# A change to a kernel

A Trainium2 kernel in raw Bass. Each change is traced through the code before it is run; then its result is given, and at the end why.

## The inputs

The reference program's inputs, by name, type and shape:

~~~text
x: float32 [8, 256, 128]
ctx_1024: float32 [8, 64, 128]
mask_1x1xSxS2_fk1: float32 [1, 1, 256, 64]
mask_BxSxS2_bk1: bool [8, 256, 64]
L0_xattn_wq: float32 [128, 128]
L0_xattn_bq: float32 [128]
L0_xattn_wk: float32 [128, 128]
L0_xattn_bk: float32 [128]
L0_xattn_wv: float32 [128, 128]
L0_xattn_bv: float32 [128]
L0_xattn_wo: float32 [128, 128]
L0_xattn_bo: float32 [128]
L0_ffn_n1_w: float32 [128]
L0_ffn_n2_w: float32 [128]
L0_ffn_wq: float32 [128, 128]
L0_ffn_wk: float32 [128, 128]
L0_ffn_wv: float32 [128, 128]
L0_ffn_wo: float32 [128, 128]
L0_ffn_qn_w: float32 [8]
L0_ffn_kn_w: float32 [8]
L0_ffn_gate_w: float32 [4, 128]
L0_ffn_e0_up: float32 [256, 128]
L0_ffn_e0_down: float32 [128, 256]
L0_ffn_e1_w1: float32 [256, 128]
L0_ffn_e1_w2: float32 [256, 128]
L0_ffn_e1_down: float32 [128, 256]
L0_ffn_e2_l1: float32 [256, 128]
L0_ffn_e2_l2: float32 [256, 256]
L0_ffn_e2_l3: float32 [256, 256]
L0_ffn_e2_l4: float32 [128, 256]
L0_ffn_e3_down: float32 [128, 128]
L0_ffn_e3_up: float32 [256, 128]
L0_ffn_e3_out: float32 [128, 256]
L1_xattn_wq: float32 [16, 128, 64]
L1_xattn_bq: float32 [16, 64]
L1_xattn_wk: float32 [16, 128, 64]
L1_xattn_bk: float32 [16, 64]
L1_xattn_wv: float32 [16, 128, 64]
L1_xattn_bv: float32 [16, 64]
L1_xattn_wo: float32 [1024, 128]
L1_xattn_bo: float32 [128]
L1_ffn_gate_w: float32 [128, 8]
L1_ffn_w1: float32 [8, 128, 512]
L1_ffn_w3: float32 [8, 128, 512]
L1_ffn_w2: float32 [8, 512, 128]
L2_xattn_Wq: float32 [128, 128]
L2_xattn_bq: float32 [128]
L2_xattn_Wk: float32 [128, 128]
L2_xattn_bk: float32 [128]
L2_xattn_Wv: float32 [128, 128]
L2_xattn_bv: float32 [128]
L2_xattn_Wo: float32 [128, 128]
L2_xattn_bo: float32 [128]
L2_ffn_Wg: float32 [8, 128]
L2_ffn_W1: float32 [8, 256, 128]
L2_ffn_W2: float32 [8, 256, 128]
L2_ffn_W3: float32 [8, 128, 256]
L3_xattn_w_cq: float32 [128]
L3_xattn_b_cq: float32 []
L3_xattn_w_c: float32 [128]
L3_xattn_b_c: float32 []
L3_xattn_w_q: float32 [128]
L3_xattn_b_q: float32 []
L3_xattn_W_l: float32 [128, 512]
L3_xattn_b_l: float32 [128]
L3_ffn_gate_w: float32 [64, 128]
L3_ffn_gate_bias: float32 [64]
L3_ffn_eg_w: float32 [64, 64, 128]
L3_ffn_eu_w: float32 [64, 64, 128]
L3_ffn_ed_w: float32 [64, 128, 64]
L3_ffn_sg_w: float32 [128, 128]
L3_ffn_su_w: float32 [128, 128]
L3_ffn_sd_w: float32 [128, 128]
~~~

## The kernel

This version passes the check below. Parts that the changes do not touch are left out, as marked.

~~~python
from contextlib import ExitStack
import concourse.bass as bass
from concourse import mybir
F32 = mybir.dt.float32
F32R = mybir.dt.float32r
BF16 = mybir.dt.bfloat16
U8 = mybir.dt.uint8
ALU = mybir.AluOpType
ACT = mybir.ActivationFunctionType
X = mybir.AxisListType.X
P = 128
B, S, D = 8, 256, 128
KEYS = 64
TILES = B * S // P
TPB = S // P
HEADS = 16
HD = D // HEADS
GROUP = 4
GROUPS = TILES // GROUP
BIG = 1.0e30
EPS_LN, EPS_RMS = 1.0e-5, 1.1920929e-07
KEEP = 32
def wait(eng, sem, value):
    if not isinstance(value, int) or value > 0:
        eng.wait_ge(sem, value)
def ds(i, n):
    return bass.ds(i * n, n)
# ... lines 28 to 30 left out
    def sb(self, name, shape, dt=F32):
        return self.stack.enter_context(self.nc.sbuf_tensor(self.tag + name, shape, dt))
    def ps(self, name, cols=512):
        return self.stack.enter_context(self.nc.psum_tensor(self.tag + name, [P, cols], F32))
    def sem(self, name):
        handle = self.stack.enter_context(self.nc.semaphore(self.tag + name))
        if self.tag:
            SPENT.append(handle.num)
        return handle
# ... lines 40 to 52 left out
def normalise(nc, tag, src, ident, root, out_T, center=True, second=None, out_natural=None, channel_scale=1.0,
# ... lines 54 to 56 left out
    with ExitStack() as stack:
# ... lines 58 to 65 left out
        ps_t = [m.ps(f"ps_t{i}") for i in range(2)]
        E = gate_w.shape[1] if gate_w is not None else 0
# ... lines 68 to 198 left out
HG = 4
ROWS = 3 * HG * HD
SUBSETS = HEADS // HG
PAIR = TPB * P
NA = 8 * HD + 8
def keep_busy(nc, bank, ones, times):
    for _ in range(times):
# ... lines 206 to 226 left out
        for row, part in ((0, 0), (32, 0 if out is self.q else 1), (64, 1 if out is self.q else 0)):
# ... lines 228 to 234 left out
def open_small(nc, tag, x, ident, root, zT, w, st, ctx2T, groupmask, takes, loads=None, arrived=None, ident_loaded=None,
               first=None):
# ... lines 237 to 244 left out
        ps_t = [m.ps(f"ps_t{i}") for i in range(2)]
# ... lines 246 to 254 left out
        cols = lambda g: slice(g * 512, (g + 1) * 512)
# ... lines 256 to 447 left out
def attend_small(nc, tag, x, w, st, ident, ident_r, groupmask, scale, ones_b, mask=None, loads=None):
    RING = 3
# ... lines 450 to 452 left out
        mx = [m.sb(f"mx{i}", [P, TPB, HEADS]) for i in range(2)]
        pT = [m.sb(f"pT{i}", [P, 8, PAIR]) for i in range(2)]
        rden = [m.sb(f"rden{i}", [P, 2, 8]) for i in range(2)]
        on = [m.sb(f"on{i}", [P, D]) for i in range(2)]
        onT = [m.sb(f"onT{i}", [P, P]) for i in range(2)]
        ps_s = [m.ps(f"ps_s{i}") for i in range(2)]
        ps_t = [m.ps(f"ps_t{i}") for i in range(RING)]
        ps_o = m.ps("ps_o")
# ... lines 461 to 467 left out
        cols = lambda b: slice(b * PAIR, (b + 1) * PAIR)
# ... lines 469 to 536 left out
            def project(n):
                pe.wait_ge(onT_ready, n + 1)
                nc.tensor.matmul(ps_w[:, 0:P], onT[n % 2][:, :], w["wo"][:, :], start=True, stop=True)\
                    .then_inc(w_done, 1)
# ... lines 541 to 643 left out
            def add(n):
                dve.wait_ge(w_done, n + 1)
                dve.wait_ge(bias_added, n + 1)
                nc.vector.tensor_tensor(x[:, n, :], x[:, n, :], ps_w[:, 0:P], ALU.add).then_inc(x_done, 1)
# ... lines 648 to 686 left out
def attend_wide(nc, tag, x, w, zT, kT_all, vT_all, ident, neg, ident_b, loads=None):
    scale = 0.125
    with ExitStack() as stack:
# ... lines 690 to 695 left out
        mx = [m.sb(f"mx{i}", [P, HEADS]) for i in range(2)]
        den = [m.sb(f"den{i}", [P, HEADS]) for i in range(2)]
        pT = [m.sb(f"pT{i}", [P, 8, P]) for i in range(2)]
        ps_q = m.ps("ps_q", 1024)
        ps_s = m.ps("ps_s", 1024)
        ps_t = m.ps("ps_t", 1024)
        ps_v = m.ps("ps_v", 512)
        ps_o = m.ps("ps_o", 512)
# ... lines 704 to 809 left out
        def _(dve):
            def step(t, r, b):
# ... lines 812 to 833 left out
                if live(t, 4):
                    dve.wait_ge(o_done, t - 3)
                    dve.wait_ge(bias_added, t - 3)
                    row = x[:, bass.ds(t - 4, 1), :].rearrange("p a b -> p (a b)")
                    nc.vector.tensor_tensor(row, row, ps_o[:, 0:D], ALU.add).then_inc(x_done, 1)
            rotate(dve, step)
def project_self(nc, tag, w, zT, ident, q_all, k_all, v_all, eps_tile):
    HALF = TILES // 2
    with ExitStack() as stack:
# ... lines 843 to 848 left out
        ps_t = {n: [m.ps(f"ps_{n}{i}") for i in range(2)] for n in "qk"}
# ... lines 850 to 854 left out
        flat = lambda half: ms[:, half.start:half.stop, :].rearrange("p a b -> p (a b)")
# ... lines 856 to 858 left out
        def _(pe):
            def project(t):
                if t >= 2:
                    pe.wait_ge(ms_ready, t - 1)
                nc.tensor.matmul(ps_p[t % 2][:, 0:3 * D], zT[:, t * P:(t + 1) * P], w["wqkv"][:, :],
                                 start=True, stop=True).then_inc(p_done, 1)
# ... lines 865 to 882 left out
        def _(act):
# ... lines 884 to 893 left out
            def high(t):
# ... lines 895 to 923 left out
        def _(dve):
# ... lines 925 to 932 left out
            def low(t):
                dve.wait_ge(high_ready, t + 1)
                for n in "qk":
                    r = low_rows[n]
                    part = out_of[n][r, t, :, :].rearrange("p g c -> p (g c)")
# ... lines 938 to 949 left out
def attend_self(nc, tag, x2, w, q_all, k_all, v_all, ident, groupmask, causal, ident_b):
    scale = float(HD) ** -0.5
    NA = 8 * HD + 8
    CH = 12
    with ExitStack() as stack:
        m = Memory(nc, stack, tag)
        qs = [m.sb(f"qs{i}", [ROWS, HEADS // HG, P], F32R) for i in range(2)]
        keys = m.sb("keys", [ROWS, TPB, HEADS // HG, P])
# ... lines 958 to 960 left out
        mx = [m.sb(f"mx{i}", [P, 4]) for i in range(2)]
        pT = [m.sb(f"pT{i}", [P, 4, P]) for i in range(2)]
        rden = m.sb("rden", [P, 2, 8])
        on = m.sb("on", [P, D])
        onT = m.sb("onT", [P, P])
        ps_s = [m.ps(f"ps_s{i}") for i in range(2)]
        ps_t = [m.ps(f"ps_t{i}") for i in range(2)]
        ps_o = [m.ps(f"ps_o{i}") for i in range(2)]
# ... lines 969 to 1019 left out
        def _(pool):
            def fill(b):
# ... lines 1022 to 1030 left out
                for kb in range(2):
                    out = vaug[kb][:, :, :].rearrange("p a (h c) -> p (a h) c", c=NA + HD)[:, :, 0:HD]
                    src = v_all[:, bass.ds(b * 2 + kb, 1), :].rearrange("p a (h d) -> p (a h) d", d=HD)
# ... lines 1034 to 1039 left out
        def _(pe):
            def step(n, r, b):
                if alive(n, 0):
# ... lines 1043 to 1050 left out
                    if r < 4:
                        keys = kbd[:, 4 * r:4 * r + 4, 0:P]
                        out3 = out[:, :].rearrange("p (h k) -> p h k", k=P)
                        diag, heads = out3, 4
                    else:
                        keys = kbd[:, 2 * (r - 4):2 * (r - 4) + 2, :]
# ... lines 1057 to 1094 left out
        def _(act):
            def step(n, r, b):
                if alive(n, 2):
                    act.wait_ge(t_done, n - 1)
                    wait(act, pv_done, n - 3)
                    nc.scalar.activation(pT[r % 2][:, :, :].rearrange("p a b -> p (a b)"), ps_t[r % 2][:, :],
                                         ACT.Copy).then_inc(pT_ready, 1)
                if alive(n, 0):
                    act.wait_ge(sub_done, n + 1)
                    nc.scalar.activation(sm[r % 3][:, :], sm[r % 3][:, :], ACT.Exp, scale=scale).then_inc(p_ready, 1)
                if found := finishing(TURN, r, b):
# ... lines 1106 to 1108 left out
                    nc.scalar.activation(onT[:, :], ps_w[:, 0:P], ACT.Copy).then_inc(onT_ready, 1)
            rotate_chunks(act, step, 8)
        @block.vector
        def _(dve):
# ... lines 1113 to 1115 left out
            for kb in range(2):
                ones = vaug[kb][:, :, 0:8 * (NA + 1)].rearrange("p a (h c) -> p a h c", c=NA + 1)
# ... lines 1118 to 1123 left out
            def step(n, r, b):
                if alive(n, 0):
                    heads = 4 if r < 4 else 2
                    dve.wait_ge(s_done, n + 1)
# ... lines 1128 to 1131 left out
                    nc.vector.tensor_tensor(sm[r % 3][:, :].rearrange("p (h k) -> p h k", h=heads), s3,
                                            mx[r % 2][:, 0:heads].unsqueeze(2).broadcast_to([P, heads, 512 // heads]),
                                            ALU.subtract).then_inc(sub_done, 1)
                if found := finishing(NORMALISE, r, b):
# ... lines 1136 to 1140 left out
                    dve.drain()
                    nc.vector.tensor_tensor(on[:, :].rearrange("p (a h d) -> p a h d", a=2, d=HD),
                                            halves[:, :, 0:8 * HD].rearrange("p a (h d) -> p a h d", d=HD),
                                            rden[:, :, :].unsqueeze(3).broadcast_to([P, 2, 8, HD]), ALU.mult)\
                        .then_inc(on_ready, 1)
                if found := finishing(ADD, r, b):
                    par, tile = found
                    dve.wait_ge(w_done, tile + 1)
# ... lines 1149 to 1309 stand in the diff
    rest, key = m.sb("g_rest", sh), m.sb("g_key", sh)
    mx, s1, s2 = m.sb("g_mx", [P, TILES]), m.sb("g_s1", [P, TILES]), m.sb("g_s2", [P, TILES])
    wide = lambda t: t[:, :].unsqueeze(2).broadcast_to(sh)
    ranks = rank[:, 0:E].unsqueeze(1).broadcast_to(sh)
    def first_of_max(values, out):
        nc.vector.tensor_reduce(mx[:, :], values, X, ALU.max)
        dve.drain()
        nc.vector.tensor_tensor(key[:, :, :], values, wide(mx), ALU.is_equal)
# ... lines 1318 to 1325 left out
    nc.vector.tensor_tensor(e[:, :, :], L[:, :, :], wide(mx), ALU.subtract).then_inc(dve_sem, 1)
# ... lines 1327 to 1346 left out
    last = nc.vector.tensor_tensor(G[:, :, :], sel[:, :, :], wide(s2), ALU.mult)
# ... lines 1348 to 1350 left out
class StreamedExperts:
    NAMES = ("w1", "w3", "w2")
    def __init__(self, nc, m, zero, E, NF, w1, w3, w2):
        self.nc, self.zero, self.E, self.NF, self.src = nc, zero, E, NF, (w1, w3, w2)
        slots = lambda n, dt: [m.sb(f"{n}_{i}", [P, NF * P], dt) for i in range(2)]
        self.raw = {n: slots(n, F32) for n in self.NAMES}
        self.high = {n: slots(n + "h", F32R) for n in self.NAMES}
        self.low = {n: slots(n + "l", F32R) for n in self.NAMES}
        self.loaded = [m.sem(f"w_loaded{i}") for i in range(2)]
        self.low_made = m.sem("low_made")
    def load(self, sp, p, e):
        for name, src in zip(self.NAMES, self.src):
            sp.dma_start(self.raw[name][e][:, :], src[bass.ds(p * 2 + e, 1)].rearrange("a p n -> p (a n)"))\
                .then_inc(self.loaded[e], 16)
    def split_step(self, pool, e, i):
        name = self.NAMES[i % 3]
        raw, high, low = (w[name][e][:, :] for w in (self.raw, self.high, self.low))
# ... lines 1368 to 1372 left out
        last = self.nc.gpsimd.tensor_tensor(low, raw, high, ALU.subtract)
# ... lines 1374 to 1387 left out
def experts_gated(nc, tag, x, z, L, rank, weights, ident, gates_dram, room, then_load=None):
    E, NF = weights.E, weights.NF
    U = 2 * GROUPS * NF
    K = 2 * GROUPS
    RING = 4
# ... lines 1393 to 1402 left out
    with ExitStack() as stack:
# ... lines 1404 to 1413 left out
        ps_a = [m.ps(f"ps_a{i}") for i in range(2)]
        ps_b = [m.ps(f"ps_b{i}") for i in range(2)]
        ps_y = [m.ps(f"ps_y{i}") for i in range(2)]
        ps_t = [m.ps(f"ps_t{i}") for i in range(2)]
# ... lines 1418 to 1431 left out
        def _(sp):
            def fetch_gate(p, k):
                src = gates_dram[bass.ds(p * 2 + k // GROUPS, 1), k % GROUPS * 512:(k % GROUPS + 1) * 512]
# ... lines 1435 to 1456 left out
            def add(p, k):
                pool.wait_ge(scale_done, p * K + k + 1)
                cols = slice(k % GROUPS * 512, (k % GROUPS + 1) * 512)
                nc.gpsimd.tensor_tensor(room[:, cols], room[:, cols], scaled[k % 2][:, :], ALU.add).then_inc(summed, 1)
# ... lines 1461 to 1533 left out
        def _(act):
# ... lines 1535 to 1544 left out
            def high(p, u):
# ... lines 1546 to 1598 left out
BATCH = 3
# ... lines 1600 to 1603 left out
class SortedWeights:
    RAW = 4
    def __init__(self, nc, m, NF, w1, w3, w2):
        self.nc, self.NF, self.src = nc, NF, (w1, w3, w2)
        self.F = NF * P
        self.span = 2 * self.F
        self.raw = [m.sb(f"raw{i}", [P, 3 * self.F]) for i in range(self.RAW)]
        self.high, self.low, self.down = (m.sb(n, [P, SORT_E * self.span], F32R) for n in ("high", "low", "down"))
        self.loaded = [m.sem(f"loaded{i}") for i in range(self.RAW)]
        self.high_made, self.low_made = m.sem("high_made"), m.sem("low_made")
    def load(self, sp, e):
        for i, src in enumerate(self.src):
# ... lines 1616 to 1624 left out
    def views(self, e):
        raw = self.raw[e % self.RAW]
        cols = slice(e * self.span, (e + 1) * self.span)
# ... lines 1628 to 1630 left out
    def make_high(self, act, e):
        up, down, high, _, down_high, _ = self.views(e)
        act.wait_ge(self.loaded[e % self.RAW], 48 * (e // self.RAW + 1))
        self.nc.scalar.activation(high, up, ACT.Copy)
        self.nc.scalar.activation(down_high, down, ACT.Copy).then_inc(self.high_made, 1)
    def make_low(self, dve, e):
        up, down, high, low, down_high, down_low = self.views(e)
        dve.wait_ge(self.high_made, e + 1)
        self.nc.vector.tensor_tensor(low, up, high, ALU.subtract)
        self.nc.vector.tensor_tensor(down_low, down, down_high, ALU.subtract).then_inc(self.low_made, 1)
def experts_sorted(nc, tag, x, L, rank, sort, weights, ident, rows, drams, prefilled, signals, then_load=None):
    NF, F = weights.NF, weights.F
    E = SORT_E
    CELLS = TILES * E
# ... lines 1645 to 1647 left out
    with ExitStack() as stack:
        m = Memory(nc, stack, tag)
        sh = [P, TILES, E]
        first, second, rest, key, place = (m.sb(n, sh) for n in ("first", "second", "rest", "key", "place"))
        chosen = m.sb("chosen", sh, BF16)
        mx1, mx2, top, share1, share2 = (m.sb(n, [P, TILES]) for n in ("mx1", "mx2", "top", "share1", "share2"))
# ... lines 1654 to 1667 left out
        part = [m.sb(f"part{i}", [P, D]) for i in range(2)]
# ... lines 1669 to 1683 left out
        ps_r, ps_c = ps_z[:, 0:CELLS], ps_y[:, 0:CELLS]
# ... lines 1685 to 1696 left out
        def _(sp):
# ... lines 1698 to 1707 left out
            for g in range(GROUPS):
                for k in range(PICKS):
                    first_row = k * B * S + g * GROUP * P
                    src = y_dram[first_row:first_row + GROUP * P, :].rearrange("(t p) d -> p t d", p=P)
# ... lines 1712 to 1743 left out
        def _(pe):
            pe.wait_ge(chosen_ready, 1)
            cells = chosen[:, :, :].rearrange("p t e -> p (t e)")
            nc.tensor.matmul(ps_c, sort["ones"], cells, start=True, stop=True)
            nc.tensor.matmul(ps_r, sort["upper"], cells, start=True, stop=False, skip_group_check=True)
            for t in range(1, TILES):
                last = nc.tensor.matmul(ps_r[:, t * E:], sort["ones"], cells[:, 0:CELLS - t * E], start=False,
                                        stop=t == TILES - 1, skip_group_check=True)
# ... lines 1752 to 1779 left out
            def down(j, off):
# ... lines 1781 to 1783 left out
                for f in range(NF):
                    hh, hl = (t[j % 2][:, f * P:(f + 1) * P] for t in (h_high, h_low))
                    both, one = (weights.down[:, bass.ds(off + f * 2 * D, n)] for n in (2 * D, D))
# ... lines 1787 to 1841 left out
        def _(dve):
            wide = lambda t: t[:, :].unsqueeze(2).broadcast_to(sh)
# ... lines 1844 to 1937 left out
def experts_mixed(nc, tag, x, x2, w, zT, L, rank):
    HID = ("a0", "a1", "u0", "u1", "b0", "b1", "g0", "v0", "g1", "v1", "c0", "c1", "d0", "p0", "p1")
    ORDER = HID[:13] + ("y0", "p0", "p1", "y1", "y2", "y3")
    ACT_OPS = ("a0", "a1", "u0", "u1", "b0", "b1", "g0", "g1", "c0", "c1", "d0", "p0", "p1")
    NB = 5
# ... lines 1943 to 1946 left out
    with ExitStack() as stack:
# ... lines 1948 to 1957 left out
        bank = {n: ps_h[i % NB] for i, n in enumerate(HID)}
# ... lines 1959 to 2001 left out
        def _(act):
            act.wait_ge(logits_shifted, 1)
            e_flat = gate_exp[:, :, :].rearrange("p a b -> p (a b)")
            nc.scalar.activation(e_flat, e_flat, ACT.Exp).then_inc(gates_exp, 1)
# ... lines 2006 to 2013 left out
        def _(dve):
            top2_gates(nc, m, dve, gates_exp, logits_shifted, L, gate_exp, G, 4, rank, 1.0e-8)
            def group(g):
# ... lines 2017 to 2025 left out
                for e in range(4):
                    dve.wait_ge(down_done, g * 4 + e + 1)
                    for j in range(GROUP):
                        row = x2[:, bass.ds(g * GROUP + j, 1), KEEP:D].rearrange("p a b -> p (a b)")
                        last = nc.vector.scalar_tensor_tensor(
                            out=row, in0=ps_y[e % 2][:, j * D + KEEP:(j + 1) * D],
                            scalar=G[:, bass.ds(g * GROUP + j, 1), e], in1=row, op0=ALU.mult, op1=ALU.add)
                    last.then_inc(added, 1)
                    dve.drain()
            first_then_others(dve, group)
            nc.vector.tensor_tensor(x[:, :, :], x[:, :, :], x2[:, :, :], ALU.add)
class ManyExperts:
    PIECES = 4
# ... lines 2039 to 2067 stand in the diff
    BLOCKS = (E * W) // P + 1
    SHARED = BLOCKS - 1
    PAIRS = E // 2
    SLOTS = 4
    SENTINEL = 3.0e38
    turned_gates = room[0:E, :]
    with ExitStack() as stack:
        m = Memory(nc, stack, tag)
        s = [m.sb(f"s{i}", [P, 512]) for i in range(3)]
        h = [m.sb(f"h{i}", [P, 512]) for i in range(3)]
        h_parts = [[m.sb(f"h_{part}{i}", [P, 512], F32R) for part in ("high", "low")] for i in range(3)]
        y = m.sb("y", [P, 512])
        gate = [m.sb(f"gate{i}", [P, 512]) for i in range(SLOTS)]
# ... lines 2081 to 2087 stand in the diff
        ps_b = [m.ps(f"ps_b{i}") for i in range(3)]
        ps_g = m.ps("ps_g")
        ps_y = m.ps("ps_y")
        gate_loaded = [m.sem(f"gate_loaded{i}") for i in range(SLOTS)]
        gates_stored = [m.sem(f"gates_stored{g}") for g in range(GROUPS)]
        (scores_ready, gates_ready, gates_turned, gates_out, a_done, b_done, s_ready, h_ready, g_ready, high_ready,
         low_ready, down_done, y_out, y_turned, added) = (m.sem(n) for n in (
             "scores_ready", "gates_ready", "gates_turned", "gates_out", "a_done", "b_done", "s_ready", "h_ready",
# ... lines 2096 to 2114 left out
        def _(sp):
            def fetch(g, pair):
                for e in range(2):
                    src = gates_dram[2 * pair + e:2 * pair + e + 1, ds(g, 512)].partition_broadcast(W)
                    sp.dma_start(gate[pair % SLOTS][e * W:(e + 1) * W, :], src).then_inc(gate_loaded[pair % SLOTS], 16)
            def group(g):
                for pair in range(PAIRS):
                    if pair >= SLOTS or not isinstance(g, int):
                        sp.wait_ge(g_ready, g * PAIRS + pair - SLOTS + 1)
# ... lines 2124 to 2131 left out
        def _(pe):
# ... lines 2133 to 2140 left out
            def step(n, c, g):
                if alive(n, 0):
# ... lines 2143 to 2146 left out
                    for bank, w, done in ((ps_a, weights.gate, a_done), (ps_b, weights.up, b_done)):
                        three_passes(nc, bank[c % 3][:, :], [part[:, cols] for part in w], rhs).then_inc(done, 1)
# ... lines 2149 to 2165 left out
        def _(act):
# ... lines 2167 to 2185 left out
            def high(n, c, g, lag):
# ... lines 2187 to 2206 left out
        def _(dve):
            flat = lambda a: a.rearrange("p a b -> p (a b)")
# ... lines 2209 to 2244 left out
            def step(n, c, g):
                if alive(n, 0):
                    dve.wait_ge(s_ready, n + 1)
                    dve.wait_ge(b_done, n + 1)
# ... lines 2249 to 2251 left out
                if alive(n, 1):
                    k, _ = of(c, g, 1)
                    dve.wait_ge(high_ready, n)
                    nc.vector.tensor_tensor(h_parts[k % 3][1][:, :], h[k % 3][:, :], h_parts[k % 3][0][:, :],
                                            ALU.subtract).then_inc(low_ready, 1)
# ... lines 2257 to 2264 left out
def arrive(nc, sem, value):
    with nc.Block() as block:
        @block.sync
        def _(sp):
            sp.wait_ge(sem, value)
def build(nc, A, out):
    with ExitStack() as top:
        m = Memory(nc, top)
        x = m.sb("x", [P, TILES, D])
        zT = m.sb("zT", [P, TILES * P])
        ident = m.sb("ident", [P, P])
# ... lines 2276 to 2278 left out
        until = m.sb("until", [P, SORT_E, SORT_E])
        starts = m.sb("starts", [1, BLOCKS])
        blank = m.sb("blank", [P, ROW])
        prefilled = m.sem("prefilled")
        groupmask = m.sb("groupmask", [ROWS, HG])
        ones = m.sb("ones", [1, P])
        zero = m.sb("zero", [P, 1])
# ... lines 2286 to 2292 stand in the diff
        two_way = {n: m.sb("L3" + n, sh) for n, sh in (
            ("w_cq", [P, 1]), ("w_c", [P, 1]), ("w_q", [P, 1]), ("b_cq", [P, 1]), ("b_c", [P, 1]), ("b_q", [P, 1]),
            ("wl", [P, 4, D]), ("b_l", [P, D]))}
        gate1, gate2 = m.sb("gate1", [P, 8]), m.sb("gate2", [P, 8])
        gate3 = m.sb("gate3", [P, 64])
        bias3 = m.sb("bias3", [P, 64])
        x_loaded = [m.sem(f"x_loaded{g}") for g in range(GROUPS)]
        ident_loaded, soonest_loaded, first_loaded, soon_loaded, later_loaded = (m.sem(n) for n in (
            "ident_loaded", "soonest_loaded", "first_loaded", "soon_loaded", "later_loaded"))
        stored = m.sem("stored")
        sorted_dram = [nc.dram_tensor(f"sorted{i}", (BLOCKS * P, ROW), F32).ap() for i in range(1)]
        y_dram = [nc.dram_tensor(f"sorted_y{i}", (PICKS * B * S, D), F32).ap() for i in range(1)]
        drams = list(zip(sorted_dram, y_dram))
        signals = [(m.sem(f"scattered{i}"), [m.sem(f"y_stored{i}_{r}") for r in range(4)]) for i in range(1)]
# ... lines 2307 to 2309 left out
        gates_dram = nc.dram_tensor("gates_by_expert", (64, B * S), F32).ap()
# ... lines 2311 to 2343 left out
        ctx_rows = mf.sb("ctx_rows", [P, B * KEYS // P, D])
        whole = lambda tile: tile[tuple(slice(None) for _ in tile.shape)]
        soonest = [(ctx_rows, A["ctx"].rearrange("(t p) d -> p t d", p=P)), (small0["wk"], A["L0wk"]),
                   (small0["bk"], A["L0bk"]), (small0["wq"], A["L0wq"]), (small0["bq"], A["L0bq"])]
        first = [(t, A["L0" + k]) for k, t in small0.items() if k in ("wv", "bv")]
        first += [(takes, A["takes"]), (eye2, A["eye2"]), (mask0, A["mask0"].rearrange("(t p) k -> p t k", p=P)),
                  (groupmask, A["groupmask"]), (causal, A["causal"]), (upper, A["upper"]),
# ... lines 2351 to 2357 stand in the diff
        later += [(gate2, A["gate2"]), (gate3, A["gate3"]), (bias3, A["bias3"])]
        with nc.Block() as block:
            @block.sync
            def _(sp):
                for g in range(GROUPS):
                    tiles = slice(g * GROUP, (g + 1) * GROUP)
                    sp.dma_start(x[:, tiles, :], A["x"].rearrange("(t p) d -> p t d", p=P)[:, tiles, :])\
                        .then_inc(x_loaded[g], 16)
                    if g == 0:
                        sp.dma_start(ident[:, :], A["ident"]).then_inc(ident_loaded, 16)
            @block.scalar
            def _(act):
                for tile, src in soonest:
                    act.dma_start(tile[tuple(slice(None) for _ in tile.shape)], src).then_inc(soonest_loaded, 16)
# ... lines 2372 to 2381 left out
        def load(tiles, loaded, blanks=()):
            def program(sp):
                for tile, src in tiles:
                    sp.dma_start(whole(tile), src).then_inc(loaded, 16)
                for dram in blanks:
                    sp.dma_start(dram.rearrange("(b p) c -> p b c", p=P),
                                 blank[:, :].unsqueeze(1).broadcast_to([P, BLOCKS, ROW])).then_inc(prefilled, 16)
            return program
        idn = ident[:, :]
# ... lines 2391 to 2440 left out
        with ExitStack() as stack:
            mw = Memory(nc, stack, "w1_")
            weights = SortedWeights(nc, mw, 4, A["L1w1"], A["L1w3"], A["L1w2"])
# ... lines 2444 to 2455 left out
        many = ManyExperts(nc, m, 66 * 64, A["L3eg"], A["L3eu"], A["L3ed"])
        with ExitStack() as stack:
            mw = Memory(nc, stack, "w2_")
            weights = StreamedExperts(nc, mw, zero[:, 0:1], 8, 2, A["L2w1"], A["L2w3"], A["L2w2"])
            z = [mw.sb(n, [P, TILES * P], F32R) for n in ("z_high", "z_low")]
            normalise(nc, "n7_", x, idn, root_ln, zT, gate_w=gate2, logits=logits[8], then=ACT.Exp, parts=z,
                      loads=weights.first_loads, meanwhile=weights.first_splits)
            experts_gated(nc, "e2_", x, z, logits[8], rank, weights, idn, gates_dram, zT,
                          lambda sp: many.load_piece(sp, 0))
# ... lines 2465 to 2471 stand in the diff
        experts_many(nc, "e3_", x, z, logits[64], bias3[:, :], many, idn,
                     gates_dram, zT)
        finish()
def lay_out(i):
    import numpy as np
    c = lambda a: np.ascontiguousarray(a)
    rows = lambda v: c(np.broadcast_to(v.reshape(1, -1), (P, v.size)))
# ... lines 2479 to 2541 left out
~~~

## The check

Each version is built for the chip and then run in the instruction-level simulator with its race detector on. The run must end, and the outputs must be finite and agree with the reference within bounds. A version can fail by a data race, a semaphore race, a deadlock, NaN or inf, wrong values, a read of memory that it has not written, or a refusal by the build. The simulator fills memory that was never written with NaN and refuses most reads of bytes that still belong to an earlier tile.

## Change 1, to the kernel above

~~~diff
--- before.py
+++ after.py
@@ -1149,161 +1149,199 @@
                     row = x2[:, bass.ds(tile, 1), KEEP:D].rearrange("p a b -> p (a b)")
                     nc.vector.tensor_tensor(row, row, ps_w[:, P + KEEP:2 * P], ALU.add).then_inc(x_done, 1)
             rotate_chunks(dve, step, 8)
-def attend_two_way(nc, tag, x, w, zT, ctxT, ctx_nat, ident, ones, many):
+def attend_two_way(nc, tag, x, w, zT, ctxT, ctx2, ident, many):
+    PAIRS = B // 2
+    W = 2 * S
     with ExitStack() as stack:
         m = Memory(nc, stack, tag)
-        R = m.sb("R", [P, B * KEYS + KEYS])
-        qrow = m.sb("qrow", [P, B * KEYS])
+        many.second_room(m)
+        R = m.sb("R", [P, B * KEYS])
         wq_bc = m.sb("wq_bc", [P, P])
         const = m.sb("const", [P, 1])
-        NS = 4
-        seqs = range(NS)
-        a = [m.sb(f"a{i}", [P, TPB, KEYS]) for i in seqs]
-        mx = [m.sb(f"mx{i}", [P, TPB]) for i in seqs]
-        rs = [m.sb(f"rs{i}", [P, TPB]) for i in seqs]
-        aT = [m.sb(f"aT{i}", [KEYS, S]) for i in seqs]
-        row = [m.sb(f"row{i}", [1, S]) for i in seqs]
-        one = [m.sb(f"one{i}", [1, 2]) for i in seqs]
-        c2q = [m.sb(f"c2q{i}", [P, S]) for i in seqs]
-        prod = [m.sb(f"prod{i}", [P, S]) for i in seqs]
-        tmp = [m.sb(f"tmp{i}", [P, S]) for i in seqs]
-        q2c = [m.sb(f"q2c{i}", [P, 1]) for i in seqs]
-        w14 = [m.sb(f"w14{i}", [P, D]) for i in seqs]
-        ps_s = [m.ps(f"ps_s{i}") for i in seqs]
-        ps_a = [m.ps(f"ps_a{i}") for i in seqs]
-        ps_c, ps_q = ps_a, ps_s[NS - 1]
-        (wq_ready, qrow_done, set_up, s_done, sub_done, exp_done, a_ready, a_turned, aT_ready,
-         row_sub, row_exp, row_ready, c_done, c2q_ready, ready, o_done, x_done, bias_added) = (m.sem(n) for n in (
-             "wq_ready", "qrow_done", "set_up", "s_done", "sub_done", "exp_done", "a_ready",
-             "a_turned", "aT_ready", "row_sub", "row_exp", "row_ready", "c_done", "c2q_ready", "ready",
-             "o_done", "x_done", "bias_added"))
+        pick = m.sb("pick", [B, B, P])
+        a = m.sb("a", [P, TILES, KEYS])
+        mx, mxc, rs = (m.sb(n, [P, TILES]) for n in ("mx", "mxc", "rs"))
+        aT = m.sb("aT", [P, B * P])
+        row = m.sb("row", [B, S])
+        top, total = m.sb("top", [B, 1]), m.sb("total", [B, 1])
+        tmp = m.sb("tmp", [P, W])
+        q2c = m.sb("q2c", [P, 2])
+        w14 = [m.sb(f"w14{i}", [P, 2, D]) for i in range(2)]
+        prod = [m.sb(f"prod{i}", [P, W]) for i in range(2)]
+        c2q = [m.sb(f"c2q{i}", [P, W]) for i in range(2)]
+        ps_s = [m.ps(f"ps_s{i}") for i in range(2)]
+        ps_t = [m.ps(f"ps_t{i}") for i in range(2)]
+        ps_x, ps_b, ps_c, ps_o = (m.ps(n) for n in ("ps_x", "ps_b", "ps_c", "ps_o"))
+        spread_in, turned_in, out_in = (ps_b, ps_s[0]), (ps_c, ps_s[1]), (ps_o, ps_t[0])
+        (wq_ready, set_up, pick_ready, s_done, mx_ready, sub_done, exp_done, a_ready, a_turned, aT_ready, mx_turned,
+         row_sub, row_exp, row_ready, b_done, w14_ready, c_done, c2q_ready, prod_ready, o_done, x_done, bias_added) = (
+             m.sem(n) for n in (
+                 "wq_ready", "set_up", "pick_ready", "s_done", "mx_ready", "sub_done", "exp_done", "a_ready", "a_turned",
+                 "aT_ready", "mx_turned", "row_sub", "row_exp", "row_ready", "b_done", "w14_ready", "c_done",
+                 "c2q_ready", "prod_ready", "o_done", "x_done", "bias_added"))
         block = stack.enter_context(nc.Block())
+        half_tiles = lambda h: slice(h * TILES // 2, (h + 1) * TILES // 2)
+        pair_cols = lambda p: slice(p * W, (p + 1) * W)
         block.sync(many.loads)
         @block.gpsimd
         def _(pool):
-            for i in range(B // NS):
-                for t in range(i * NS * TPB, (i + 1) * NS * TPB):
-                    last = nc.gpsimd.tensor_tensor(x[:, t, :], x[:, t, :], w["b_l"][:, :], ALU.add)
-                last.then_inc(bias_added, 1)
-                for piece in (2 * i, 2 * i + 1):
-                    many.make_low(pool, piece)
+            many.make_low(pool, 0)
+            for t in range(TILES):
+                nc.gpsimd.tensor_tensor(x[:, t, :], x[:, t, :], w["b_l"][:, :], ALU.add).then_inc(bias_added, 1)
+            for piece in range(1, many.PIECES):
+                many.make_low(pool, piece)
         @block.tensor
         def _(pe):
             pe.wait_ge(wq_ready, 1)
-            nc.tensor.matmul(ps_q[:, :], wq_bc[:, :], ctxT[:, :], start=True, stop=True).then_inc(qrow_done, 1)
+            for h in range(2):
+                keys = ctxT[:, h * B * KEYS // 2:(h + 1) * B * KEYS // 2].rearrange("p (b k) -> p b k", k=KEYS)
+                nc.tensor.matmul(ps_s[h][:, :].rearrange("p (b j k) -> p b j k", j=TPB, k=KEYS), wq_bc[:, :],
+                                 keys.unsqueeze(2).broadcast_to([P, B // 2, TPB, KEYS]), start=True, stop=False,
+                                 skip_group_check=True)
             pe.wait_ge(set_up, 1)
-            for i in range(B // NS):
-                for r in seqs:
-                    wait(pe, x_done, (i - 1) * NS + r + 1)
+            for h in range(2):
+                for i in range(TILES // 2):
+                    t = h * TILES // 2 + i
+                    b = t // TPB
+                    last = nc.tensor.matmul(ps_s[h][:, i * KEYS:(i + 1) * KEYS], zT[:, t * P:(t + 1) * P],
+                                            R[:, b * KEYS:(b + 1) * KEYS], start=False, stop=True, skip_group_check=True)
+                last.then_inc(s_done, 1)
+            pe.wait_ge(mx_ready, 2)
+            for j in range(TPB):
+                last = nc.tensor.transpose(ps_x[0:B, j * P:(j + 1) * P],
+                                           mxc[:, :].rearrange("p (b j) -> p j b", j=TPB)[:, j, :], ident)
+            last.then_inc(mx_turned, 1)
+            for h in range(2):
+                pe.wait_ge(a_ready, h + 1)
+                for i in range(B // 2):
+                    b = h * B // 2 + i
+                    last = nc.tensor.transpose(ps_t[h][:, i * P:(i + 1) * P],
+                                               a[:, TPB * b:TPB * b + TPB, :].rearrange("p j k -> p (j k)"), ident)
+                last.then_inc(a_turned, 1)
+            def spread_rows(p):
+                wait(pe, w14_ready, p - 1)
+                for i in range(2):
+                    last = nc.tensor.matmul(spread_in[p % 2][:, i * S:(i + 1) * S], pick[:, 2 * p + i, :], row[:, :],
+                                            start=True, stop=True)
+                last.then_inc(b_done, 1)
+            def mix_keys(p):
+                pe.wait_ge(aT_ready, p // 2 + 1)
+                wait(pe, c2q_ready, p - 1)
+                wait(pe, prod_ready, p - 1)
+                for i in range(2):
+                    b = 2 * p + i
                     for j in range(TPB):
-                        last = nc.tensor.matmul(ps_s[r][:, j * P:(j + 1) * P], zT[:, (i * NS + r) * S + j * P:(i * NS + r) * S + (j + 1) * P],
-                                                R[:, bass.ds((i * NS + r) * KEYS, 2 * KEYS)], start=True, stop=True)
-                    last.then_inc(s_done, 1)
-                for r in seqs:
-                    pe.wait_ge(a_ready, i * NS + r + 1)
-                    for j in range(TPB):
-                        nc.tensor.transpose(ps_a[r][0:1, S + j * P:S + (j + 1) * P], mx[r][:, j:j + 1], ident)
-                    for j in range(TPB):
-                        last = nc.tensor.transpose(ps_a[r][0:KEYS, j * P:(j + 1) * P], a[r][:, j, :], ident)
-                    last.then_inc(a_turned, 1)
-                for r in seqs:
-                    pe.wait_ge(aT_ready, i * NS + r + 1)
-                    pe.wait_ge(row_sub, i * NS + r + 1)
-                    nc.tensor.matmul(ps_c[r][:, 0:S], ctx_nat[:, i * NS + r, :], aT[r][:, :], start=True, stop=True)
-                    pe.wait_ge(row_ready, i * NS + r + 1)
-                    nc.tensor.matmul(ps_c[r][:, S:2 * S], ones, row[r][:, :], start=True, stop=True)\
-                        .then_inc(c_done, 1)
-                for r in seqs:
-                    pe.wait_ge(ready, i * NS + r + 1)
-                    for j in range(TPB):
-                        cols = slice(j * P, (j + 1) * P)
-                        out = ps_s[r][:, S + j * P:S + (j + 1) * P]
-                        nc.tensor.matmul(out, zT[:, (i * NS + r) * S + j * P:(i * NS + r) * S + (j + 1) * P], w14[r][:, :], start=True, stop=False)
-                        nc.tensor.matmul(out, c2q[r][:, cols], w["wl"][:, 1, :], start=False, stop=False)
-                        last = nc.tensor.matmul(out, prod[r][:, cols], w["wl"][:, 2, :], start=False, stop=True)
-                    last.then_inc(o_done, 1)
+                        half = slice(j * KEYS, (j + 1) * KEYS)
+                        last = nc.tensor.matmul(turned_in[p % 2][:, i * S + j * P:i * S + (j + 1) * P], ctx2[half, b, :],
+                                                aT[half, b * P:(b + 1) * P], start=True, stop=True)
+                last.then_inc(c_done, 1)
+            def project(p):
+                wait(pe, x_done, p - 1)
+                pe.wait_ge(c2q_ready, p + 1)
+                pe.wait_ge(w14_ready, p + 1)
+                pe.wait_ge(prod_ready, p + 1)
+                for i in range(2 * TPB):
+                    out, cols = out_in[p % 2][:, i * D:(i + 1) * D], slice(i * P, (i + 1) * P)
+                    t = 2 * TPB * p + i
+                    nc.tensor.matmul(out, zT[:, t * P:(t + 1) * P], w14[p % 2][:, i // TPB, :], start=True, stop=False)
+                    nc.tensor.matmul(out, c2q[p % 2][:, cols], w["wl"][:, 1, :], start=False, stop=False)
+                    last = nc.tensor.matmul(out, prod[p % 2][:, cols], w["wl"][:, 2, :], start=False, stop=True)
+                last.then_inc(o_done, 1)
+            pe.wait_ge(pick_ready, 1)
+            pe.wait_ge(row_ready, 1)
+            for p in range(PAIRS + 1):
+                if p < PAIRS:
+                    spread_rows(p)
+                    mix_keys(p)
+                if p > 0:
+                    project(p - 1)
         @block.scalar
         def _(act):
-            for i in range(B // NS):
-                for r in seqs:
-                    act.wait_ge(sub_done, i * NS + r + 1)
-                    flat = a[r][:, :, :].rearrange("p a b -> p (a b)")
-                    nc.scalar.activation(flat, flat, ACT.Exp).then_inc(exp_done, 1)
-                for r in seqs:
-                    act.wait_ge(a_turned, i * NS + r + 1)
-                    nc.scalar.activation(aT[r][:, :], ps_a[r][0:KEYS, 0:S], ACT.Copy).then_inc(aT_ready, 1)
-                    act.wait_ge(row_sub, i * NS + r + 1)
-                    nc.scalar.activation(row[r][:, :], row[r][:, :], ACT.Exp).then_inc(row_exp, 1)
-                many.make_high(act, 2 * i + 1)
-                for r in seqs:
-                    act.wait_ge(c_done, i * NS + r + 1)
-                    nc.scalar.activation(c2q[r][:, :], ps_c[r][:, 0:S], ACT.Copy).then_inc(c2q_ready, 1)
-                if i < B // NS - 1:
-                    many.make_high(act, 2 * i + 2)
+            nc.scalar.activation(pick[:, :, :], ident[0:B, 0:B].unsqueeze(2).broadcast_to([B, B, P]), ACT.Copy)\
+                .then_inc(pick_ready, 1)
+            for h in range(2):
+                act.wait_ge(sub_done, h + 1)
+                flat = a[:, half_tiles(h), :].rearrange("p t k -> p (t k)")
+                nc.scalar.activation(flat, flat, ACT.Exp).then_inc(exp_done, 1)
+            act.wait_ge(row_sub, 1)
+            nc.scalar.activation(row[:, :], row[:, :], ACT.Exp).then_inc(row_exp, 1)
+            for h in range(2):
+                act.wait_ge(a_turned, h + 1)
+                nc.scalar.activation(aT[:, h * B * P // 2:(h + 1) * B * P // 2], ps_t[h][:, :], ACT.Copy)\
+                    .then_inc(aT_ready, 1)
+            def turned_keys(p):
+                act.wait_ge(c_done, p + 1)
+                wait(act, o_done, p - 1)
+                nc.scalar.activation(c2q[p % 2][:, :], turned_in[p % 2][:, :], ACT.Copy).then_inc(c2q_ready, 1)
+            many.make_high(act, 1)
+            for p in range(PAIRS):
+                turned_keys(p)
+                if p == 1:
+                    many.make_high(act, 2)
+            many.make_high(act, 3)
         @block.vector
         def _(dve):
-            nc.vector.tensor_copy(wq_bc[:, :], w["w_q"][:, 0:1].broadcast_to([P, P]))
-            nc.vector.tensor_tensor(const[:, :], w["b_q"][:, 0:1], w["b_c"][:, 0:1], ALU.add).then_inc(wq_ready, 1)
-            nc.vector.tensor_scalar(R[:, 0:B * KEYS], ctxT[:, :], w["w_cq"][:, 0:1], w["w_c"][:, 0:1],
-                                    ALU.mult, ALU.add)
-            nc.vector.memset(R[:, B * KEYS:], 0.0)
+            nc.vector.tensor_copy(wq_bc[:, :], w["w_q"][:, 0:1].broadcast_to([P, P])).then_inc(wq_ready, 1)
+            nc.vector.tensor_tensor(const[:, :], w["b_q"][:, 0:1], w["b_c"][:, 0:1], ALU.add)
+            nc.vector.tensor_scalar(R[:, :], ctxT[:, :], w["w_cq"][:, 0:1], w["w_c"][:, 0:1], ALU.mult, ALU.add)\
+                .then_inc(set_up, 1)
             dve.drain()
             nc.vector.tensor_tensor(const[:, :], const[:, :], w["b_cq"][:, 0:1], ALU.add)
+            wide = lambda tile, h: tile[:, half_tiles(h)].unsqueeze(2).broadcast_to([P, TILES // 2, KEYS])
+            for h in range(2):
+                dve.wait_ge(s_done, h + 1)
+                scores = ps_s[h][:, :].rearrange("p (t k) -> p t k", k=KEYS)
+                nc.vector.tensor_reduce(mx[:, half_tiles(h)], scores, X, ALU.max)
+                dve.drain()
+                nc.vector.tensor_scalar(mxc[:, half_tiles(h)], mx[:, half_tiles(h)], const[:, 0:1], None, ALU.add)\
+                    .then_inc(mx_ready, 1)
+                dve.drain()
+                nc.vector.scalar_tensor_tensor(out=a[:, half_tiles(h), :], in0=scores, scalar=const[:, 0:1],
+                                               in1=wide(mxc, h), op0=ALU.add, op1=ALU.subtract).then_inc(sub_done, 1)
+            def normalise_keys(h):
+                dve.wait_ge(exp_done, h + 1)
+                nc.vector.reduce_sum(rs[:, half_tiles(h)], a[:, half_tiles(h), :], X)
+                dve.drain()
+                nc.vector.reciprocal(rs[:, half_tiles(h)], rs[:, half_tiles(h)])
+                dve.drain()
+                nc.vector.tensor_tensor(a[:, half_tiles(h), :], a[:, half_tiles(h), :], wide(rs, h), ALU.mult)\
+                    .then_inc(a_ready, 1)
+            dve.wait_ge(mx_turned, 1)
+            nc.vector.tensor_reduce(top[:, :], ps_x[0:B, 0:S], X, ALU.max)
             dve.drain()
-            dve.wait_ge(qrow_done, 1)
-            nc.vector.tensor_scalar(qrow[:, :], ps_q[:, :], const[:, 0:1], None, ALU.add).then_inc(set_up, 1)
+            nc.vector.tensor_scalar(row[:, :], ps_x[0:B, 0:S], top[:, 0:1], None, ALU.subtract).then_inc(row_sub, 1)
+            normalise_keys(0)
+            dve.wait_ge(row_exp, 1)
+            nc.vector.reduce_sum(total[:, :], row[:, :], X)
             dve.drain()
-            for i in range(B // NS):
-                for r in seqs:
-                    dve.wait_ge(s_done, i * NS + r + 1)
-                    nc.vector.tensor_tensor(a[r][:, :, :],
-                                            ps_s[r][:, 0:S].rearrange("p (j k) -> p j k", k=P)[:, :, 0:KEYS],
-                                            qrow[:, ds(i * NS + r, KEYS)].unsqueeze(1).broadcast_to([P, TPB, KEYS]),
-                                            ALU.add)
-                    dve.drain()
-                    nc.vector.tensor_reduce(mx[r][:, :], a[r][:, :, :], X, ALU.max)
-                    dve.drain()
-                    nc.vector.tensor_tensor(a[r][:, :, :], a[r][:, :, :],
-                                            mx[r][:, :].unsqueeze(2).broadcast_to([P, TPB, KEYS]), ALU.subtract)\
-                        .then_inc(sub_done, 1)
-                for r in seqs:
-                    dve.wait_ge(exp_done, i * NS + r + 1)
-                    nc.vector.reduce_sum(rs[r][:, :], a[r][:, :, :], X)
-                    dve.drain()
-                    nc.vector.reciprocal(rs[r][:, :], rs[r][:, :])
-                    dve.drain()
-                    nc.vector.tensor_tensor(a[r][:, :, :], a[r][:, :, :],
-                                            rs[r][:, :].unsqueeze(2).broadcast_to([P, TPB, KEYS]), ALU.mult)\
-                        .then_inc(a_ready, 1)
-                for r in seqs:
-                    dve.wait_ge(aT_ready, i * NS + r + 1)
-                    nc.vector.tensor_reduce(one[r][:, 0:1], ps_a[r][0:1, S:2 * S], X, ALU.max)
-                    dve.drain()
-                    nc.vector.tensor_scalar(row[r][:, :], ps_a[r][0:1, S:2 * S], one[r][:, 0:1], None, ALU.subtract)\
-                        .then_inc(row_sub, 1)
-                for r in seqs:
-                    dve.wait_ge(row_exp, i * NS + r + 1)
-                    nc.vector.reduce_sum(one[r][:, 1:2], row[r][:, :], X)
-                    dve.drain()
-                    nc.vector.reciprocal(one[r][:, 1:2], one[r][:, 1:2])
-                    dve.drain()
-                    nc.vector.tensor_scalar(row[r][:, :], row[r][:, :], one[r][:, 1:2], None, ALU.mult)\
-                        .then_inc(row_ready, 1)
-                for r in seqs:
-                    dve.wait_ge(c2q_ready, i * NS + r + 1)
-                    nc.vector.tensor_tensor(tmp[r][:, :], zT[:, ds(i * NS + r, S)], ps_c[r][:, S:2 * S], ALU.mult)
-                    dve.drain()
-                    nc.vector.reduce_sum(q2c[r][:, :], tmp[r][:, :], X)
-                    dve.drain()
-                    nc.vector.scalar_tensor_tensor(out=w14[r][:, :], in0=w["wl"][:, 3, :], scalar=q2c[r][:, 0:1],
-                                                   in1=w["wl"][:, 0, :], op0=ALU.mult, op1=ALU.add)
-                    nc.vector.tensor_tensor(prod[r][:, :], zT[:, ds(i * NS + r, S)], c2q[r][:, :], ALU.mult).then_inc(ready, 1)
-                dve.wait_ge(bias_added, i + 1)
-                for r in seqs:
-                    dve.wait_ge(o_done, i * NS + r + 1)
-                    xs = x[:, bass.ds((i * NS + r) * TPB, TPB), :]
-                    nc.vector.tensor_tensor(xs, xs, ps_s[r][:, S:2 * S].rearrange("p (j d) -> p j d", d=D), ALU.add)\
-                        .then_inc(x_done, 1)
+            nc.vector.reciprocal(total[:, :], total[:, :])
+            dve.drain()
+            nc.vector.tensor_scalar(row[:, :], row[:, :], total[:, 0:1], None, ALU.mult).then_inc(row_ready, 1)
+            normalise_keys(1)
+            def add(p):
+                dve.wait_ge(o_done, p + 1)
+                dve.wait_ge(bias_added, 2 * TPB * (p + 1))
+                xs = x[:, 2 * TPB * p:2 * TPB * (p + 1), :]
+                nc.vector.tensor_tensor(xs, xs, out_in[p % 2][:, :].rearrange("p (t d) -> p t d", d=D), ALU.add)\
+                    .then_inc(x_done, 1)
+            for p in range(PAIRS):
+                dve.wait_ge(b_done, p + 1)
+                nc.vector.tensor_tensor(tmp[:, :], zT[:, pair_cols(p)], spread_in[p % 2][:, :], ALU.mult)
+                dve.drain()
+                nc.vector.reduce_sum(q2c[:, :], tmp[:, :].rearrange("p (b s) -> p b s", s=S), X)
+                dve.drain()
+                wait(dve, o_done, p - 1)
+                for i in range(2):
+                    last = nc.vector.scalar_tensor_tensor(out=w14[p % 2][:, i, :], in0=w["wl"][:, 3, :],
+                                                          scalar=q2c[:, i:i + 1], in1=w["wl"][:, 0, :],
+                                                          op0=ALU.mult, op1=ALU.add)
+                last.then_inc(w14_ready, 1)
+                dve.wait_ge(c_done, p + 1)
+                nc.vector.tensor_tensor(prod[p % 2][:, :], zT[:, pair_cols(p)], turned_in[p % 2][:, :], ALU.mult)\
+                    .then_inc(prod_ready, 1)
+                if p > 0:
+                    add(p - 1)
+            add(PAIRS - 1)
 def top2_gates(nc, m, dve, act_sem, dve_sem, L, e, G, E, rank, eps, done=None):
     sh = [P, TILES, E]
     sel, pick = m.sb("g_sel", sh), m.sb("g_pick", sh)
@@ -2039,29 +2077,36 @@
     def __init__(self, nc, m, cols, eg, eu, ed):
         self.nc, self.src = nc, (eg, eu, ed)
         self.piece = cols // self.PIECES
-        self.raw = [m.sb(n + "_raw", [P, self.piece]) for n in ("eg", "eu", "ed")]
-        self.loaded, self.high_made, self.low_made = (m.sem(n) for n in ("loaded", "high_made", "low_made"))
+        self.raw = [[m.sb(n + "_raw", [P, self.piece]) for n in ("eg", "eu", "ed")]]
+        self.loaded = [m.sem(f"loaded{i}") for i in range(2)]
+        self.high_made, self.low_made = m.sem("high_made"), m.sem("low_made")
     def make_room(self, m):
         self.gate, self.up, self.down = self.parts = [
             [m.sb(n + part, [P, self.piece * self.PIECES], F32R) for part in ("_high", "_low")]
             for n in ("eg", "eu", "ed")]
+    def second_room(self, m):
+        self.raw.append([m.sb(n + "_raw", [P, self.piece]) for n in ("eg", "eu", "ed")])
     def load_piece(self, sp, i):
-        for raw, src in zip(self.raw, self.src):
-            sp.dma_start(raw[:, :], src[:, bass.ds(i * self.piece, self.piece)]).then_inc(self.loaded, 16)
+        for raw, src in zip(self.raw[i % 2], self.src):
+            sp.dma_start(raw[:, :], src[:, bass.ds(i * self.piece, self.piece)]).then_inc(self.loaded[i % 2], 16)
     def loads(self, sp):
-        for i in range(1, self.PIECES):
-            sp.wait_ge(self.low_made, i)
+        self.load_piece(sp, 1)
+        for i in range(2, self.PIECES):
+            sp.wait_ge(self.low_made, i - 1)
             self.load_piece(sp, i)
     def make_high(self, act, i):
-        act.wait_ge(self.loaded, i * 48 + 48)
-        for raw, (high, _) in zip(self.raw, self.parts):
+        act.wait_ge(self.loaded[i % 2], 48 * (i // 2 + 1))
+        for raw, (high, _) in zip(self.raw[i % 2], self.parts):
             last = self.nc.scalar.activation(high[:, bass.ds(i * self.piece, self.piece)], raw[:, :], ACT.Copy)
         last.then_inc(self.high_made, 1)
     def make_low(self, pool, i):
         pool.wait_ge(self.high_made, i + 1)
-        for raw, (high, low) in zip(self.raw, self.parts):
-            cols = bass.ds(i * self.piece, self.piece)
-            last = self.nc.gpsimd.tensor_tensor(low[:, cols], raw[:, :], high[:, cols], ALU.subtract)
+        part = self.piece // 3
+        for raw, (high, low) in zip(self.raw[i % 2], self.parts):
+            for k in range(3):
+                cols = bass.ds(i * self.piece + k * part, part)
+                last = self.nc.gpsimd.tensor_tensor(low[:, cols], raw[:, k * part:(k + 1) * part], high[:, cols],
+                                                    ALU.subtract)
         last.then_inc(self.low_made, 1)
 def experts_many(nc, tag, x, z, L, bias, weights, ident, gates_dram, room):
     E, W, GRP = 64, 64, 8
@@ -2081,7 +2126,7 @@
         G = m.sb("G", [P, TILES, E])
         grp = m.sb("grp", [P, TILES, 12])
         grp_rest = m.sb("grp_rest", [P, TILES, 12])
-        cand, rest = (raw[:, 0:TILES * (E + 2)].rearrange("p (t e) -> p t e", e=E + 2) for raw in weights.raw[0:2])
+        cand, rest = (raw[:, 0:TILES * (E + 2)].rearrange("p (t e) -> p t e", e=E + 2) for raw in weights.raw[0][0:2])
         top = m.sb("top", [P, TILES, 8])
         den = m.sb("den", [P, TILES])
         ps_a = [m.ps(f"ps_a{i}") for i in range(3)]
@@ -2286,7 +2331,7 @@
         eps = m.sb("eps", [P, 3])
         logits = {E: m.sb(f"logits{E}", [P, TILES, E]) for E in (4, 8)}
         ctxT = m.sb("ctxT", [P, B * KEYS])
-        ctx_nat = m.sb("ctx_nat", [KEYS, B, D])
+        ctx_nat = m.sb("ctx_nat", [P, B, D])
         small2 = {n: m.sb("L2" + n, sh) for n, sh in (
             ("wq", [P, D]), ("wk", [P, D]), ("wv", [P, D]), ("wo", [P, D]), ("bq", [P, 1]), ("bk", [P, 1]),
             ("bv", [P, D]), ("bo", [P, D]))}
@@ -2351,7 +2396,7 @@
                   (mask1, A["mask1"].rearrange("(t p) k -> p t k", p=P)), (small0["wo"], A["L0wo"]),
                   (small0["bo"], A["L0bo"])]
         soon = [(rank, A["rank"]), (until, A["until"].rearrange("p (a b) -> p a b", b=SORT_E)), (starts, A["starts"]),
-                (ctx_nat, A["ctx"].rearrange("(b k) d -> k b d", k=KEYS))]
+                *((ctx_nat[half * KEYS:(half + 1) * KEYS, :, :], A["ctx"].rearrange("(b k) d -> k b d", k=KEYS)) for half in range(2))]
         soon += [(t, A["L0f" + k]) for k, t in self_w.items()] + [(t, A["L1" + k]) for k, t in wide1.items()]
         soon += [(gate1, A["gate1"])]
         later = [(t, A["L2" + k]) for k, t in small2.items()] + [(t, A["L3" + k]) for k, t in two_way.items()]
@@ -2465,7 +2510,7 @@
         clear_spent(nc)
         many.make_room(m)
         normalise(nc, "n8_", x, idn, root_ln, zT, then=ACT.Exp, before=lambda act: many.make_high(act, 0))
-        attend_two_way(nc, "t3_", x, two_way, zT, ctxT, ctx_nat, idn, ones[:, :], many)
+        attend_two_way(nc, "t3_", x, two_way, zT, ctxT, ctx_nat, idn, many)
         z = [m.sb(n, [P, TILES * P], F32R) for n in ("z_high", "z_low")]
         logits[64] = m.sb("logits64", [P, TILES, 64])
         normalise(nc, "n9_", x, idn, root_ln, zT, gate_w=gate3, logits=logits[64], then=ACT.Sigmoid, parts=z)
~~~

### Trace

1. Hunks in order.
- `attend_two_way` is rewritten: all 16 tiles are scored at once into `ps_s[0..1]`, then four pairs of sequences (`PAIRS` = 4, `W` = 512) go through `spread_in` = (`ps_b`, `ps_s[0]`), `turned_in` = (`ps_c`, `ps_s[1]`), `out_in` = (`ps_o`, `ps_t[0]`). New buffers: `pick`, `mxc`, `aT` [128, 1024], `row` [8, 256], double `w14`, `prod`, `c2q`.
- `ManyExperts`: two raw sets, two `loaded` semaphores, `second_room`, `make_low` in three parts.
- `experts_many`: `weights.raw[0][0:2]`.
- `ctx_nat` becomes [128, 8, 128], loaded by two DMAs.
- The call drops `ones`.

2. Counts. Eight `m.ps` tensors of 512 fp32 take exactly the eight banks. The semaphore list has 22 names for 22 variables. `piece` = 4224 / 4 = 1056, `part` = 352, and 3 × 352 = 1056. SBUF grows by 3 × 4224 = 12672 bytes per partition for `second_room`; the total cannot be formed from the printed lines. `m.sb(n + "_raw")` carries the tag "t3_", so the names differ from the first set.

3. Weight pieces. Piece 0 goes to `raw[0]`, `loaded[0]` = 48; `make_high(act, 0)` waits 48. Piece 1 goes to `raw[1]`, `loaded[1]` = 48. Piece 2 waits `low_made` ≥ 1 (piece 0 fully read), target 96 on `loaded[0]`. Piece 3 waits `low_made` ≥ 2, target 96 on `loaded[1]`. Each wait is for the full total of all DMAs issued on that semaphore. Is there a cycle? `make_high(act, 2)` needs `low_made` 1, which Pool gives first; `make_high(act, 3)` needs `make_low(pool, 1)`, which needs only `make_high(act, 1)`. No cycle. `experts_many` uses `raw[0]`, which lives in the outer `m`.

4. `ctx_nat` loads. `soon` gains one entry, each a slice AP; `whole(tile)` indexes it with full slices. The wait value on `soon_loaded` is in lines left out.

5. Score accumulation. The first matmul per bank has `start=True` and writes all 4 × 2 × 64 = 512 columns on 128 partitions (`wq_bc` is [128, 128]), so every written-bit is set. The eight later matmuls with `start=False` add into 64 columns each: t = 0 uses `R[:, 0:64]`, t = 15 uses b = 7, `R[:, 448:512]`. `set_up` guards `R`, `wq_ready` guards `wq_bc`. The sum is the score without `const`; `mxc` = max + const, and `a` = (scores + const) − `mxc`. Drains separate each dependent Vector step; the second write of `const` is followed by the drain after the first `tensor_reduce` before `const` is read.

6. Layouts. `mxc` viewed as "p j b" gives column b × 2 + j; transposed to `ps_x[0:8, j*128:...]`, row b holds sequence b. `a[:, 2b:2b+2, :]` transposed gives partitions j × 64 + k, matching `half`, and `ctx2` holds the same context in both halves. `pick[:, b, :]` is [8, 128] with row b all ones, which broadcasts `row[b]`. `aT_ready` ≥ p // 2 + 1 covers b = 0..3 for p = 0, 1 and b = 4..7 for p = 2, 3. The values follow the old formula.

7. Reuse of score and transpose banks. `spread_rows(1)` writes `ps_s[0]`; its last earlier reader incremented `sub_done` 1, which precedes `exp_done` 1, `a_ready` 1, awaited by PE. `mix_keys(1)` writes `ps_s[1]`, covered through `a_ready` 2. `project(1)` writes `ps_t[0]`, read by the ACT copy that gave `aT_ready` 1, awaited in `mix_keys(0)`. `spread_rows(2)` waits `w14_ready` ≥ 1, which follows the drain after the read of `ps_b`. `mix_keys(2)` waits `c2q_ready` ≥ 1 and `prod_ready` ≥ 1. `project(2)` waits `x_done` ≥ 1. These close.

8. SBUF rings. `c2q[0]` at p = 2 waits `o_done` ≥ 1; `w14[0]` and `prod[0]` at p = 2 follow `wait(dve, o_done, 1)`. `tmp` at p + 1 is rewritten after drains. `q2c` is rewritten after a drain that follows the `w14` reads. `add(3)` waits `bias_added` ≥ 16, and Pool gives 16.

9. Deadlock? PE order: spread 0, mix 0, spread 1, mix 1, project 0, spread 2, mix 2, project 1. Vector at p = 1 ends with `add(0)` (`o_done` 1); at p = 2 needs `b_done` 3, which needs `w14_ready` 1. `project(2)` needs `x_done` 1 and `prod_ready` 3, both reachable. ACT's `turned_keys(2)` follows `make_high(act, 2)`, reachable by step 3. No cycle.

10. Two readers of `turned_in`. ACT: `act.wait_ge(c_done, p + 1)` then `activation(c2q[p % 2], turned_in[p % 2][:, :], ACT.Copy)`. Vector: `dve.wait_ge(c_done, p + 1)` then `tensor_tensor(prod[p % 2], zT, turned_in[p % 2][:, :], mult)`. Does anything order the two? The removed code had `dve.wait_ge(c2q_ready, ...)` before Vector touched `ps_c` and read `c2q` from SBUF for `prod`; that wait is gone. At p = 0 Vector's earlier waits are `b_done` 1 and `c_done` 1, neither following the ACT copy; ACT waits on nothing from Vector's `prod`. Both read all 128 partitions of bank `ps_c`. The Trainium skill, page "PSUM — Partial Sum Buffer", states that a ScalarE read with a VectorE read on one bank × quadrant raises a collision and returns wrong data, reads against reads included. The pair is unordered for p = 0, 1, 2 and 3.

11. Row tiles in `mix_keys`. Matmuls j = 0 (rows 0–63) and j = 1 (rows 64–127) are issued back to back into the same bank `turned_in[p % 2]`, on all four quadrants, at columns 0:128 and 128:256, with no semaphore between them. The same page states that different row tiles may not access one bank at once, that software must synchronise them, and that such writes raise the collision. Program order of matmuls does not keep them apart, since row tiles overlap in time. This arises at p = 0, i = 0, before the reads of step 10.

12. Operands. The transpose input from `mxc` has stride 2 in the free dimension, partitions from dim 0. The moving operand with a zero step has three free dims and 512 columns, one bank. Each Vector instruction has at most one PSUM tensor input. Pool touches only SBUF, and its nine `make_low` parts are disjoint. Whether the builder accepts the zero-step moving operand, the Trainium skill does not say.

13. Weighing. Values, semaphore counts and waits close. Two PSUM bank conflicts remain: the unsynchronised row-tile writes in `mix_keys(0)`, met first, and the unordered ScalarE and VectorE reads of `ps_c`. Both are unordered on every schedule and fall in the same class. A refusal for SBUF space is possible but cannot be shown. The forecast is a data race, a PSUM bank conflict on `turned_in`.

Verdict before the run: it fails with a data race (chance of passing: 22 in 100).

### Result

The version failed with a data race.

~~~text
PsumBankConflict: PSUM bank conflict (core 0): PE WRITE(t3_ps_c) and the earlier PE WRITE(t3_ps_c) both use PSUM bank 6, partitions 0-31, and nothing orders them: the earlier instruction is PE instruction #4305 and engine PE is only synchronized with PE instructions through #4298. PSUM collision: two Tensor Engine matmuls from different row tiles (stationary operands at SBUF partitions 0 and 64, tiling mode 64x128) write the same PSUM bank quadrant (partitions 0-127 and 0-127) without ordering. The PE array runs different row tiles of one tiling mode concurrently; on trn2 this is NRT error 1004 (PSUM_COLLISION) at 4 or more fp32 columns per matmul and silently wrong sums at 1-2 columns.
Prior Instruction I-12146 :  PE Matmult wait:S[t3_aT_ready]>=1 out=[dt.float32@t3_ps_c_set:[[512, 128], [1, 128]]] in=[dt.float32@t3_aT_set:[[1024, 64], [1, 128]], dt.float32@ctx_nat_set:[[1024, 64], [1, 128]]] start_tensor_calc=True stop_tensor_calc=True tile_size=(64, 128) tile_position=(0, 0) 
Current Instruction I-12147 :  PE Matmult out=[dt.float32@t3_ps_c_set+128:[[512, 128], [1, 128]]] in=[dt.float32@t3_aT_set+65536:[[1024, 64], [1, 128]], dt.float32@ctx_nat_set+65536:[[1024, 64], [1, 128]]] start_tensor_calc=True stop_tensor_calc=True tile_size=(64, 128) tile_position=(64, 0) 
~~~

## Trying a fix

Step 11 found it: I-12146 (row 0) and I-12147 (row 64, `t3_ps_c_set+128`) are j = 0 and j = 1 of `mix_keys(0)`, both in bank 6; PE is synchronized only through #4298, before #4305. A wait between the halves is owed, and one for step 10's readers.

~~~diff
--- before.py
+++ after.py
@@ -1229,11 +1229,13 @@
                 wait(pe, c2q_ready, p - 1)
                 wait(pe, prod_ready, p - 1)
-                for i in range(2):
-                    b = 2 * p + i
-                    for j in range(TPB):
-                        half = slice(j * KEYS, (j + 1) * KEYS)
+                for j in range(TPB):
+                    half = slice(j * KEYS, (j + 1) * KEYS)
+                    if j > 0:
+                        pe.wait_ge(c_done, TPB * p + j)
+                    for i in range(2):
+                        b = 2 * p + i
                         last = nc.tensor.matmul(turned_in[p % 2][:, i * S + j * P:i * S + (j + 1) * P], ctx2[half, b, :],
                                                 aT[half, b * P:(b + 1) * P], start=True, stop=True)
-                last.then_inc(c_done, 1)
+                    last.then_inc(c_done, 1)
             def project(p):
                 wait(pe, x_done, p - 1)
@@ -1271,5 +1273,5 @@
                     .then_inc(aT_ready, 1)
             def turned_keys(p):
-                act.wait_ge(c_done, p + 1)
+                act.wait_ge(c_done, TPB * (p + 1))
                 wait(act, o_done, p - 1)
                 nc.scalar.activation(c2q[p % 2][:, :], turned_in[p % 2][:, :], ACT.Copy).then_inc(c2q_ready, 1)
@@ -1337,5 +1339,5 @@
                                                           op0=ALU.mult, op1=ALU.add)
                 last.then_inc(w14_ready, 1)
-                dve.wait_ge(c_done, p + 1)
+                dve.wait_ge(c2q_ready, p + 1)
                 nc.vector.tensor_tensor(prod[p % 2][:, :], zT[:, pair_cols(p)], turned_in[p % 2][:, :], ALU.mult)\
                     .then_inc(prod_ready, 1)
~~~

Both j = 0 matmuls of a pair now finish before a j = 1 matmul starts. `c_done` rises by 2 per pair, and the ACT copy waits for `TPB * (p + 1)`. Vector reads `turned_in` only after that copy, which also closes step 10. No semaphore or bank is added, and the copy never waits for the same pair's `prod`, so no cycle forms. The remaining risk is a later fault in the new code or the phase after it. Chance of passing: 83 in 100.

The patched version passed the check.

The pass confirms that the wait on `c_done` inside `mix_keys` removes the reported conflict; the patched version was not run on a chip. It cures the fault and keeps the change's layout and banks, but gives up the overlap of the two row tiles and of the two reads of `turned_in`. The `c2q_ready` hunk was not run alone, so the pass does not prove that it was needed.

## Why change 1 failed

The rule that decides the case is in the Trainium skill, page "PSUM — Partial Sum Buffer": different row tiles must not access one bank at once, and software must order them. At 128 columns a chip would raise error 1004. Before the change `aT[r]` and `ctx_nat` had only `KEYS` partitions, a single row tile, and Vector waited for `c2q_ready` before it read `ps_c`.

The trace in hindsight. Step 11 decided it, and step 13 ranked that conflict first. Step 4 rested on left-out lines for `soon_loaded`. The run reached `mix_keys`, so the build accepted the SBUF growth of step 2, the slices of step 4 and the zero-step moving operand of step 12. The reader conflict of step 10 was never reported by a run; the patched version orders those reads as well.

To carry over. When a change slices matmul operands at different start partitions (0 and 64), check that matmuls of different row tiles that can be in flight together do not write the same PSUM bank and quadrant, or have a semaphore wait between them; program order on TensorE does not separate them.
